# A change to a kernel

A Trainium2 kernel in raw Bass. Each change is traced through the code before it is run; then its result is given, and at the end why.

## The inputs

The reference program's inputs, by name, type and shape:

~~~text
x: float32 [3125, 128]
src: int32 [100000]
dst: int32 [100000]
edge_type_4: int32 [100000]
edge_weight: float32 [100000]
L0_gnn_W1w: float32 [128, 128]
L0_gnn_W1b: float32 [128]
L0_gnn_U1w: float32 [128, 128]
L0_gnn_U1b: float32 [128]
L0_gnn_W2w: float32 [128, 128]
L0_gnn_W2b: float32 [128]
L0_gnn_U2w: float32 [128, 128]
L0_gnn_U2b: float32 [128]
L0_gnn_W3w: float32 [128, 128]
L0_gnn_W3b: float32 [128]
L0_gnn_U3w: float32 [128, 128]
L0_gnn_U3b: float32 [128]
L0_gnn_bn_g: float32 [128]
L0_gnn_bn_b: float32 [128]
L0_gnn_m_w0: float32 [128, 128]
L0_gnn_m_b0: float32 [128]
L0_gnn_m_bng: float32 [128]
L0_gnn_m_bnb: float32 [128]
L0_gnn_m_w1: float32 [128, 128]
L0_gnn_m_b1: float32 [128]
L1_gnn_W: float32 [4, 128, 128]
L1_gnn_attn_src: float32 [4, 4, 32]
L1_gnn_attn_dst: float32 [4, 4, 32]
L1_gnn_bias: float32 [128]
L1_gnn_ln_gamma: float32 [128]
L1_gnn_ln_beta: float32 [128]
L2_gnn_q_w: float32 [128, 128]
L2_gnn_q_b: float32 [128]
L2_gnn_k_w: float32 [128, 128]
L2_gnn_v_w: float32 [128, 128]
L2_gnn_out_w: float32 [128, 128]
L2_gnn_out_b: float32 [128]
L2_gnn_g1: float32 [128]
L2_gnn_b1: float32 [128]
L2_gnn_lin1_w: float32 [512, 128]
L2_gnn_lin1_b: float32 [512]
L2_gnn_lin2_w: float32 [128, 512]
L2_gnn_lin2_b: float32 [128]
L2_gnn_g2: float32 [128]
L2_gnn_b2: float32 [128]
L3_gnn_Wm: float32 [257, 128]
L3_gnn_bm: float32 [128]
L3_gnn_W1: float32 [256, 128]
L3_gnn_b1: float32 [128]
L3_gnn_W2: float32 [128, 128]
L3_gnn_b2: float32 [128]
~~~

## The kernel

This version passes the check below. Parts that the changes do not touch are left out, as marked.

~~~python
from contextlib import ExitStack, contextmanager
import concourse.bass as bass
from concourse import mybir
F32 = mybir.dt.float32
F16 = mybir.dt.float16
BF16 = mybir.dt.bfloat16
I32 = mybir.dt.int32
ALU = mybir.AluOpType
ACT = mybir.ActivationFunctionType
AX = mybir.AxisListType
P = 128
N, D, E = 3125, 128, 100000
NB = -(-N // P)
# ... lines 14 to 17 left out
TURNS = 28
# ... lines 19 to 22 left out
RING = 4
# ... lines 24 to 27 left out
SIZES = [3, 2, 3, 2]
PER_HALF = len(SIZES)
# ... lines 30 to 33 left out
HOTS = 4
# ... lines 35 to 41 left out
BATCH = FOUND * P
# ... lines 43 to 69 left out
ROWS = ["L0_gnn_m_b1", "L1_gnn_bias", "L1_gnn_ln_gamma", "L1_gnn_ln_beta", "L2_gnn_q_b", "L3_gnn_bm", "L3_gnn_b2"]
# ... lines 71 to 74 left out
def hold(eng, sem, value):
    eng.wait_ge(sem, value)
    eng.nop(nofuse=True)
# ... lines 78 to 80 left out
    def sem(name):
        sems.append(nc.alloc_semaphore(f"{of}_{name}"))
        return sems[-1]
# ... lines 84 to 88 left out
def allocate(nc, ctx):
# ... lines 90 to 113 left out
    m.ones = sb("ones", [P, P])
# ... lines 115 to 125 left out
    m.arena = sb("arena", [P, ARENA])
    m.psum = ctx.enter_context(nc.psum_tensor("psum", [P, 8, 512], F32))
# ... lines 128 to 138 left out
    m.keys2 = dram("keys2", [T // HALF, NB * P], F16)
# ... lines 140 to 144 left out
        self.m, self.at = m, 0
# ... lines 146 to 160 left out
def setup_phase(nc, m, I):
    with phase(nc, "setup_phase") as sem:
# ... lines 163 to 201 left out
        hot_made = [sem(f"hot_made{h}") for h in range(2)]
# ... lines 203 to 217 left out
        with nc.Block() as block:
            @block.gpsimd
            def _(eng):
# ... lines 221 to 224 left out
                eng.memset(m.ones[:, :], 1.0).then_inc(const, 1)
# ... lines 226 to 259 left out
            def _(eng):
# ... lines 261 to 265 left out
                with eng.Fori(0, TURNS) as i:
                    eng.dma_start(lanes(m.seg_rows)[:, bass.ds(i * BODY, BODY), :].rearrange("p t f -> p (t f)"), zeros).then_inc(zeroed, 16)
# ... lines 268 to 281 left out
            def _(eng):
# ... lines 283 to 296 left out
                eng.activation(src_c, m.src[:, 0:T], ACT.Identity, bias=centre).then_inc(srcf_made, 1)
# ... lines 298 to 310 left out
                for r, name in enumerate(ROWS):
                    eng.dma_start(m.rows[:, r, :], I[name].partition_broadcast(P)).then_inc(l_small, 16)
# ... lines 313 to 315 left out
                eng.dma_start(m.edge_w[:, :], I["L3_gnn_Wm"][2 * D, :].partition_broadcast(P)).then_inc(l_small, 16)
                eng.wait_ge(l_small, 16 * SMALL)
            @block.tensor
            def _(eng):
# ... lines 320 to 322 left out
                for h in range(2):
                    eng.nop().then_inc(hot_free[h], 1)
                with eng.Fori(0, TURNS) as i:
                    for h in range(2):
                        eng.wait_ge(hot_made[h], 2 * i + 2)
# ... lines 328 to 339 left out
                eng.matmul(ps[:, 6, 64:64 + NB], m.ones[:, :], deg, start=True, stop=True).then_inc(cum_done, 1)
# ... lines 341 to 361 left out
            def _(eng):
# ... lines 363 to 381 left out
                with eng.Fori(0, TURNS) as i:
                    for h in range(2):
                        eng.wait_ge(hot_free[h], i + 1)
                        eng.tensor_tensor(hot_lo[h], spread(iota[:, 0:LOW], 1, [P, HALF, LOW]),
                                          spread(lo[:, bass.ds(i * BODY + h * HALF, HALF)], 2, [P, HALF, LOW]), ALU.is_equal).then_inc(hot_made[h], 1)
                        eng.tensor_tensor(hot_hi[h], spread(iota[:, 0:HIGH], 1, [P, HALF, HIGH]),
                                          spread(hi[:, bass.ds(i * BODY + h * HALF, HALF)], 2, [P, HALF, HIGH]), ALU.is_equal).then_inc(hot_made[h], 1)
# ... lines 389 to 446 left out
def grouped(g):
    first = (g // PER_HALF) * HALF + sum(SIZES[:g % PER_HALF]) + g % PER_HALF
# ... lines 449 to 453 left out
def layer0_edges(nc, m, I):
    with phase(nc, "layer0_edges") as sem:
# ... lines 456 to 460 left out
        keys = [A(HALF, P, dt=F16) for _ in range(2)]
# ... lines 462 to 464 left out
        hot = [A(N + 1, dt=BF16)[:, 0:N] for _ in range(HOTS)]
# ... lines 466 to 475 left out
        first = sem("lane_first_row")
        landed = [sem(f"x_rows_landed{h}") for h in range(2)]
        keys_in = [sem(f"keys_landed{h}") for h in range(2)]
# ... lines 479 to 485 left out
        hot_made, hot_by_scalar = sem("one_hots_made"), sem("one_hots_by_scalar")
        apart = sem("distances_made")
# ... lines 488 to 498 left out
        with nc.Block() as block:
            @block.sync
            def _(eng):
                def load(h, t):
                    eng.dma_start(xr[h], lanes(m.seg_rows)[:, t, :]).then_inc(landed[h], 16)
                def load_keys(h, t):
                    eng.dma_start(keys[h], m.src_lanes[t, :].rearrange("t l -> (t l)").partition_broadcast(P)).then_inc(keys_in[h], 16)
# ... lines 506 to 528 left out
            def _(eng):
                eng.indirect_dma_start(out=xr[1][:, HALF - 1, :], out_offset=None, in_=I["x"],
                                       in_offset=bass.IndirectOffsetOnAxis(ap=m.lane_first[:, 0:1], axis=0)).then_inc(first, 16)
# ... lines 532 to 534 left out
                with eng.Fori(0, TURNS) as i:
                    for g in range(GROUPS):
                        eng.wait_ge(kept, i * GROUPS + g + 2)
                        eng.wait_ge(ranked, (i * GROUPS + g + 1) * 2 + 1)
                        for k in range(len(grouped(g))):
# ... lines 540 to 542 left out
                            eng.nop(nofuse=True).then_inc(passed, 1)
# ... lines 544 to 548 left out
            def _(eng):
# ... lines 550 to 558 left out
                eng.engine_nop().then_inc(hot_made, 1)
                eng.wait_ge(first, 16)
# ... lines 561 to 578 left out
                def one_hot(i, n):
# ... lines 580 to 583 left out
                    eng.tensor_scalar(hot[n % HOTS], m.node_ids, of[:, CENTRED, s:s + 1], None, ALU.is_equal).then_inc(hot_made, 1)
                def group(i, g, started):
# ... lines 586 to 594 left out
                    eng.wait_ge(keys_in[h], 16 * i + 16)
# ... lines 596 to 609 left out
                def turn(i, started):
# ... lines 611 to 619 left out
                    eng.tensor_copy(keeps, m.keep[:, bass.ds(i * BODY, BODY)]).then_inc(staged, 1)
                    eng.tensor_copy(marks[:, SRC, :], m.src[:, bass.ds(i * BODY, BODY)]).then_inc(staged, 1)
# ... lines 622 to 630 left out
                last = TURNS - 1
# ... lines 632 to 638 left out
            def _(eng):
# ... lines 640 to 642 left out
                eng.nop().then_inc(summed, DEEP)
                eng.nop().then_inc(put, PLACED)
                eng.wait_ge(order_set, 1 + DEEP)
                def place(i, n):
# ... lines 647 to 649 left out
                    else:
                        eng.wait_ge(hot_made, turn_of * len(BY_VECTOR) + BY_VECTOR.index(k) + 2)
# ... lines 652 to 673 left out
            def _(eng):
                eng.nop().then_inc(weighed, 1)
                eng.nop().then_inc(kept, 1)
# ... lines 677 to 686 left out
                def one_hot(i, n):
# ... lines 688 to 690 left out
                    eng.activation(hot[n % HOTS], m.node_ids, ACT.Abs, bias=marks[:, CENTRED, s:s + 1], scale=-1.0).then_inc(apart, 1)
                    eng.wait_ge(apart, i * len(BY_SCALAR) + BY_SCALAR.index(n) + 1)
                    eng.activation(hot[n % HOTS], hot[n % HOTS], ACT.Relu, bias=m.ones[:, 0:1], scale=-1.0).then_inc(hot_by_scalar, 1)
                def turn(i, started):
                    eng.wait_ge(weighed, i * BODY + 1)
                    eng.activation(vals, m.val[:, bass.ds(i * BODY, BODY)], ACT.Copy).then_inc(vals_staged, 1)
                    eng.wait_ge(vals_staged, i + 1)
                    for g in range(GROUPS):
                        h, q = g // PER_HALF, g // 2
                        eng.wait_ge(summed, i * GROUPS + g + 1)
                        for k, s in enumerate(grouped(g)):
                            eng.wait_ge(carried, i * BODY + s + 2)
                            eng.activation(xv[g % DEEP][:, k, 0:D], xr[h][:, s % HALF, :], ACT.Copy, scale=vals[:, s:s + 1]).then_inc(weighed, 1)
# ... lines 704 to 707 left out
                        eng.activation(xp[q][:, g % 2, :], xr[h][:, s % HALF, :], ACT.Copy, scale=vals[:, s:s + 1]).then_inc(weighed, 1)
# ... lines 709 to 724 left out
    def __init__(self, eng, sem, start=0):
        self.eng, self.sem, self.n = eng, sem, start
# ... lines 727 to 741 left out
def layer0_nodes(nc, m, I):
    with phase(nc, "layer0_nodes") as sem:
# ... lines 744 to 749 left out
        bias = A(3)
        st_b = A(len(REALCH), 6)
        mv_b = A(2)
        sd_b, scale, shift = A(1), A(1), A(1)
# ... lines 754 to 794 left out
        with nc.Block() as block:
            @block.sync
            def _(eng):
                for k, name in enumerate(("L1_gnn_attn_src", "L1_gnn_attn_dst")):
                    eng.dma_start(attn[:, k, :], I[name].rearrange("r h d -> (r h d)").partition_broadcast(P)).then_inc(attn_in, 16)
# ... lines 800 to 884 left out
            def _(eng):
# ... lines 886 to 889 left out
                def gates(k):
                    at, n = CHUNKS[k]
                    eng.wait_ge(u_sum, k + 1)
                    eng.activation(uT[:, at:at + n], ps[:, u_bank(k), 0:n], ACT.Relu, bias=bias[:, 0:1]).then_inc(u_made, 1)
                    eng.wait_ge(r_sum, k + 1)
                    eng.activation(rT[:, at:at + n], ps[:, k, 0:n], ACT.Relu, bias=bias[:, 1:2]).then_inc(r_made, 1)
                eng.wait_ge(vec, 3)
                in_turns((turned_sum, gates))
                for k, (at, n) in enumerate(CHUNKS):
                    eng.wait_ge(f_sum, k + 1)
                    eng.activation(fT[:, at:at + n], ps[:, f_bank(k), 0:n], ACT.Tanh, bias=bias[:, 2:3]).then_inc(f_made, 1)
                eng.wait_ge(var1, 1)
                eng.activation(sd_b, mv_b[:, 1:2], ACT.Sqrt, bias=m.eps[:, 0:1]).then_inc(root1, 1)
                eng.wait_ge(scale1, 1)
                for k, (at, n) in enumerate(CHUNKS):
                    eng.activation(hT[:, at:at + n], oT[:, at:at + n], ACT.Relu, bias=shift, scale=scale).then_inc(h_made, 1)
                for k, (at, n) in enumerate(CHUNKS):
                    eng.wait_ge(g_sum, k + 1)
                    eng.activation(gT[:, at:at + n], ps[:, k % 2, 0:n], ACT.Identity, bias=c("L0_gnn_m_b0")).then_inc(g_made, 1)
                eng.wait_ge(var2, 1)
                eng.activation(sd_b, mv_b[:, 1:2], ACT.Sqrt, bias=m.eps[:, 0:1]).then_inc(root2, 1)
                eng.wait_ge(scale2, 1)
                for k, (at, n) in enumerate(CHUNKS):
                    eng.activation(h2T[:, at:at + n], gT[:, at:at + n], ACT.Relu, bias=shift, scale=scale).then_inc(h2_made, 1)
                def root(k):
                    b0, b1 = blocks(k)
                    eng.wait_ge(varn, k + 1)
                    eng.activation(sd_n[:, b0:b1], mv_n[:, b0:b1, 1], ACT.Sqrt, bias=m.eps[:, 0:1]).then_inc(rootn, 1)
# ... lines 918 to 1004 left out
        self.before = before
# ... lines 1006 to 1019 left out
    return eng.scalar_tensor_tensor(out=gap, in0=top, scalar=FLOOR, in1=e, op0=ALU.max, op1=ALU.subtract)
# ... lines 1021 to 1026 left out
IN_PSUM = 6
WEIGHED1 = 2
def layer1_edges(nc, m, I):
    with phase(nc, "layer1_edges") as sem:
# ... lines 1031 to 1036 left out
        apart = [apart_sb[:, t, :] if t < HALF - IN_PSUM else m.psum[:, 8 - HALF + t, :] for t in range(HALF)]
        feat = [A(HALF, HS) for _ in range(RING - 1)]
        W = HALF * HS
# ... lines 1040 to 1051 left out
        hot = [A(HALF, REL) for _ in range(2)]
# ... lines 1053 to 1059 left out
        exped, hot_made, masked, filled = sem("exponentials"), sem("relations_staged"), sem("features_apart"), sem("state_columns_filled")
# ... lines 1061 to 1065 left out
        def nth(i, k):
            return i * RING + k
        def half(i, k):
            return (i + k // RING, k % RING)
# ... lines 1070 to 1075 left out
        def edges(i, k):
            return bass.ds(i * (RING * HALF) + k * HALF, HALF)
        def inner(t):
            return t[:, :, 1:COLS].rearrange("p a t -> p t a")
        with nc.Block() as block:
            @block.sync
            def _(eng):
# ... lines 1083 to 1085 left out
                with eng.Fori(0, LOOPS) as i:
                    for k in range(RING):
                        hold(eng, summed, sums_before(i, k) + SUMS1)
                        hold(eng, filled, 2 * nth(i, k) + 4)
                        eng.dma_start(lanes(m.rows1)[:, edges(i, k), :], rows[k % 2]).then_inc(stored, 16)
                        hold(eng, stored, 16 * RING * i + 16 * k + 16)
                        eng.nop().then_inc(rows_free, 1)
            @block.gpsimd
            def _(eng):
                eng.indirect_dma_start(out=ed_first, out_offset=None, in_=m.dst1,
                                       in_offset=bass.IndirectOffsetOnAxis(ap=m.lane_first[:, 0:1], axis=0)).then_inc(ed_first_in, 16)
                with eng.Fori(0, LOOPS) as i:
                    for k in range(RING):
                        hold(eng, staged[k], i + 1)
                        hold(eng, masked, masked_before(i, k) - (RING - 1) * MASKED1)
                        hold(eng, direct, DIRECT * (nth(i, k) + 1))
# ... lines 1102 to 1105 left out
            def _(eng):
# ... lines 1107 to 1118 left out
                eng.nop().then_inc(masked, RING * MASKED1)
                eng.nop().then_inc(direct, DIRECT * RING)
# ... lines 1121 to 1124 left out
                def exponentials(i, k):
                    hold(eng, landed[k], 16 * HALF * (i + 1))
                    eng.activation(idx[k], m.src_rel[:, edges(i, RING + k)], ACT.Copy).then_inc(staged[k], 1)
                    hold(eng, scored, SCORES1 * nth(i, k) + SCORES1 + 1)
                    hold(eng, masked, masked_before(i, k) - MASKED1)
                    eng.activation(hot[k % 2], m.other_rel[:, edges(i, k), :], ACT.Relu, bias=m.ones[:, 0:1]).then_inc(hot_made, 1)
                    eng.activation(ex[k % 2], gap[k % 2], ACT.Exp, scale=-1.0).then_inc(exped, 1)
                    eng.activation(e[:, :, 0:1], fwd[:, :, HALF:COLS], ACT.Copy).then_inc(carried, 1)
                    stage_resets(*half(i, k + 2))
                def set_apart(i, k, ts):
                    for t in ts:
                        eng.wait_ge(summed, sums_before(i, k) - SUMS1 + OLD1 + t + 1)
                        for r in range(REL):
                            eng.activation(apart[t][:, r * D:(r + 1) * D], feat[k][:, t, 0:D], ACT.Copy, scale=hot[k % 2][:, t, r:r + 1]).then_inc(masked, 1)
                def turn(i, last):
                    for k in range(RING):
                        eng.wait_ge(hot_made, nth(i, k) + 1)
                        eng.wait_ge(weighed, weighed_before(i, k) + 2)
                        set_apart(i, k, range(APART // 2))
                        if k + 1 < RING or not last:
                            exponentials(*half(i, k + 1))
                        set_apart(i, k, range(APART // 2, APART))
                        hold(eng, summed, sums_before(i, k))
                        stage_keeps(*half(i, k + 1))
                        eng.wait_ge(rows_free, nth(i, k) + 1)
                        fill((k - 1) % RING)
                exponentials(0, 0)
                with eng.Fori(0, LOOPS - 1) as i:
# ... lines 1153 to 1157 left out
            def _(eng):
# ... lines 1159 to 1189 left out
                def score(i, k, step):
                    now = e[:, :, 1:COLS]
                    eng.wait_ge(scored, SCORES1 * nth(i, k) + step + 1)
                    if step == 0:
                        eng.wait_ge(landed[k], 16 * HALF * (i + 1))
                        eng.wait_ge(marks, nth(i, k) + 1)
# ... lines 1196 to 1201 left out
                    else:
                        if step == 3:
                            eng.wait_ge(carried, nth(i, k) + 1)
                        ins = maxima_step(eng, step - 2, resets[k % 2], e, fwd, top[k], gap[k % 2])
                    ins.then_inc(scored, 1)
                def weigh(i, k, step):
                    if step == 0:
                        eng.wait_ge(exped, nth(i, k) + 1)
# ... lines 1210 to 1214 left out
                def weigh_apart(i, k):
                    for t in range(APART, HALF):
                        ins = eng.tensor_tensor(apart[t].rearrange("p (r a d) -> p r a d", a=H1, d=D1),
# ... lines 1218 to 1220 left out
                def add_up(i, k, scores=True):
# ... lines 1222 to 1224 left out
                    eng.wait_ge(rows_free, nth(i, k) + 2)
                    eng.wait_ge(kept, 2 * nth(i, k) + 2)
# ... lines 1227 to 1231 left out
                    for j in range(HALF):
                        if j < APART:
                            eng.wait_ge(masked, masked_before(i, k) + REL * (j + 1))
                        elif j == APART:
                            eng.wait_ge(direct, DIRECT * (RING + nth(i, k) + 1))
                        v.wait()
                        v.put(eng.scalar_tensor_tensor(out=row[:, j, 0:SUM], in0=row[:, j - 1, 0:SUM] if j else old, scalar=keeps[h][:, j:j + 1],
                                                       in1=apart[j], op0=ALU.mult, op1=ALU.add))
                        if scores and j < SCORES1:
                            score(*half(i, k + 2), j)
                        if j == 1:
                            weigh_apart(i, k)
                        if scores and j >= HALF - 2:
                            weigh(*half(i, k + 2), j - (HALF - 2))
                    v.wait()
                    assert v.n == SUMS1
# ... lines 1248 to 1253 left out
                with eng.Fori(0, LOOPS - 1) as i:
# ... lines 1255 to 1258 left out
                eng.wait_ge(filled, 2 * nth(LOOPS, 0) + 2)
                f.then(eng.tensor_copy(m.lane_end[:, 0:R1], rows[1][:, HALF - 1, :]))
KEPT_AT = ARENA - NB * D
def carry_sums(nc, m, states, chunks, heads):
    with phase(nc, f"carry_sums_{heads}") as sem:
        A = Arena(m)
        W, C, H, DH = chunks * P, chunks, heads, P // heads
# ... lines 1266 to 1273 left out
        part = A(W + C * H)
        ps = m.psum
        assert A.at <= KEPT_AT
        kept_in = m.arena[:, KEPT_AT:KEPT_AT + NB * D].rearrange("p (b f) -> p b f", f=D)
        bias = m.rows[:, ROWS.index("L1_gnn_bias"), :]
# ... lines 1279 to 1287 left out
        with nc.Block() as block:
# ... lines 1289 to 1316 left out
            def _(eng):
# ... lines 1318 to 1359 left out
                for c in range(C):
                    v.put(eng.tensor_tensor(part[:, c * P:(c + 1) * P].rearrange("p (a d) -> p a d", d=DH),
                                            ps[:, 4 + c, 0:P].rearrange("p (a d) -> p a d", d=DH),
                                            spread(dm[:, 1, c * H:(c + 1) * H], 2, [P, H, DH]), ALU.mult))
                    v.put(eng.tensor_tensor(part[:, W + c * H:W + (c + 1) * H], head(c, ps[:, 4 + c, P:2 * P]), dm[:, 1, c * H:(c + 1) * H], ALU.mult))
                v.wait()
                v.put(eng.tensor_tensor(row[:, 0:W + C * H], row[:, 0:W + C * H], part, ALU.add))
# ... lines 1367 to 1369 left out
                if heads == H1:
                    v.then(eng.tensor_tensor(kept_in, m.xN[:, :, :], spread(bias, 1, [P, NB, D]), ALU.add))
def layer1_nodes(nc, m, I):
    with phase(nc, "layer1_nodes") as sem:
# ... lines 1374 to 1392 left out
        assert A.at <= KEPT_AT
# ... lines 1394 to 1406 left out
        with nc.Block() as block:
# ... lines 1408 to 1459 left out
            def _(eng):
# ... lines 1461 to 1464 left out
                def root(n, k):
                    b0, b1 = blocks(k)
                    eng.wait_ge(varn[n], k + 1)
                    eng.activation(sd_n[:, b0:b1], mv_n[:, b0:b1, 1], ACT.Sqrt, bias=m.eps[:, 0:1]).then_inc(rootn[n], 1)
# ... lines 1469 to 1472 left out
                def norm_behind(k):
                    b0, b1 = blocks(k)
                    eng.wait_ge(scaled, k + 1)
                    for b in range(b0, b1):
                        t = eng.activation(m.xN[:, b, :], y[:, b, :], ACT.Identity, bias=behind[:, b:b + 1], scale=sd_n[:, b:b + 1])
                    t.then_inc(x_made, 1)
                def keys_values(k):
# ... lines 1480 to 1482 left out
                    for h in range(2):
# ... lines 1484 to 1487 left out
                        else:
                            eng.nop().then_inc(kv_made, 1)
                in_turns((exponentials, None, lambda k: root(0, k), lambda k: root(1, k), norm_behind, turned, keys_values))
            @block.vector
            def _(eng):
                v = Steps(eng, vec)
                scale = float(D2) ** -0.5
                v.put(eng.tensor_tensor(shifted, m.xN[:, :, :], spread(r("L1_gnn_ln_beta"), 1, [P, NB, D]), ALU.add))
                v.put(eng.tensor_scalar(q_bias, r("L2_gnn_q_b"), scale, None, ALU.mult))
# ... lines 1497 to 1543 left out
                def queries(k):
                    b0, b1 = blocks(k)
                    eng.wait_ge(qkv_sum, k + 1)
                    eng.scalar_tensor_tensor(out=q2[:, b0:b1, :], in0=ps[:, 2 + k % 2, 0:CHUNKS[k][1]].rearrange("p (b f) -> p b f", f=D), scalar=scale,
                                             in1=spread(q_bias, 1, [P, b1 - b0, D]), op0=ALU.mult, op1=ALU.add).then_inc(q_made, 1)
                in_turns((exponents, relations, keep_sums, norm, scales, None, queries))
SCORES2 = 3 + 4
# ... lines 1551 to 1558 stand in the diff
        kv = [A(HALF, 2 * D) for _ in range(RING)]
        q = [A(HALF, D) for _ in range(2)]
        rows = [A(HALF, R2) for _ in range(2)]
        prod = A(HALF, D)
        used_up = m.wt[:, 0:8, :].rearrange("p a b -> p (a b)")
# ... lines 1564 to 1566 left out
        hot = A(NB * P, dt=BF16)
        KEYS = [(0, 13), (13, NB)]
        keys = [m.src_rel[:, 0:13 * P // 2].bitcast(F16), m.other_rel[:, :, :].rearrange("p t r -> p (t r)")[:, 0:(NB - 13) * P].bitcast(F16)]
        lanes_found = A(P, dt=F16)
        block_at, lane_ids = A(NB), A(1)
        found = m.psum[:, 2, 0:2 * D]
        tab = [kv[3 - c].rearrange("p t f -> p (t f)")[:, 0:(b - a) * 2 * D] for c, (a, b) in enumerate(KEYS)]
# ... lines 1574 to 1576 left out
        old = A(D + H2)
        all_keeps = A(D, COLS)
        keeps = [A(HALF) for _ in range(2)]
        resets = [used_up[:, 6 * H2 * COLS + h * (H2 * COLS + 1):6 * H2 * COLS + (h + 1) * (H2 * COLS + 1)] for h in range(2)]
        idx = [A(HALF, dt=I32) for _ in range(RING)]
# ... lines 1582 to 1588 stand in the diff
        begun = sem("buffers_begun")
        last_kept, in_psum = sem("last_queries_kept"), sem("queries_in_psum")
        scored, summed = sem("score_steps_of_this_half"), sem("sum_steps_of_this_half")
        scores_made, olds_made, sums_made = sem("halves_scored"), sem("old_sums_scaled"), sem("halves_summed")
        exped, filled = sem("exponentials"), sem("state_columns_filled")
# ... lines 1594 to 1598 left out
        def nth(i, k):
            return i * RING + k
        def half(i, k):
            return (i + k // RING, k % RING)
        def edges(i, k):
            return bass.ds(i * (RING * HALF) + k * HALF, HALF)
        with nc.Block() as block:
            @block.sync
# ... lines 1607 to 1623 stand in the diff
                        eng.nop().then_inc(rows_free, 1)
                for c, (a, b) in enumerate(KEYS):
                    eng.dma_start(tab[c].rearrange("p (b f) -> p b f", f=2 * D), m.table2.rearrange("(b p) f -> p b f", p=P)[:, a:b, :]).then_inc(tab_in[c], 16)
                for k in range(2):
                    load(0, k)
                eng.dma_start(lanes_found[0:HALVES, :], m.src_lanes[0:T, :].rearrange("(n t) l -> n t l", t=HALF)[:, HALF - 1, :]).then_inc(lanes_in, 16)
# ... lines 1630 to 1636 stand in the diff
                turn(LOOPS - 1, False, True)
            @block.gpsimd
            def _(eng):
                eng.indirect_dma_start(out=prod[:, 0, :], out_offset=None, in_=m.query2,
                                       in_offset=bass.IndirectOffsetOnAxis(ap=m.lane_first[:, 0:1], axis=0)).then_inc(q_first, 16)
                eng.iota(block_at, [[P, NB]], base=-HALF_N, channel_multiplier=0, allow_small_or_imprecise_dtypes=True).then_inc(ids_made, 1)
                eng.iota(lane_ids, [[0, 1]], base=0, channel_multiplier=-1, allow_small_or_imprecise_dtypes=True).then_inc(ids_made, 1)
# ... lines 1644 to 1650 left out
                gather(0, HALF)
                with eng.Fori(1, LOOPS) as i:
                    gather(i, HALF - 1)
            @block.tensor
# ... lines 1655 to 1672 stand in the diff
                def stage_marks(k, at):
                    eng.activation(resets[k % 2][:, 0:H2 * COLS].rearrange("p (a t) -> p a t", t=COLS)[:, :, 1:COLS],
                                   spread(m.reset[:, at], 1, [P, H2, HALF]), ACT.Copy).then_inc(marks, 1)
                    eng.activation(all_keeps[:, :, 1:COLS], spread(m.keep[:, at], 1, [P, D, HALF]), ACT.Copy).then_inc(marks, 1)
# ... lines 1677 to 1683 left out
                def split():
                    for c, (a, b) in enumerate(KEYS):
                        eng.wait_ge(tab_in[c], 16)
                        eng.activation(part_cols[0][:, a * 2 * D:b * 2 * D], tab[c], ACT.Copy).then_inc(high_made, 1)
# ... lines 1688 to 1699 stand in the diff
                    eng.activation(kv[k][:, HALF - 1, :], found, ACT.Copy).then_inc(found_in, 1)
                eng.wait_ge(begun, 6)
                stage_marks(0, edges(0, 0))
                eng.wait_ge(q_first, 16)
                keep_query(0, 0, prod[:, 0, :])
                eng.nop().then_inc(found_in, RING)
# ... lines 1706 to 1708 left out
                def turn(i, first, last):
                    for k in range(RING):
                        h = k % 2
                        hold(eng, landed[k], 16 * ((HALF - 1) * i + HALF))
# ... lines 1713 to 1720 stand in the diff
                        hold(eng, olds_made, nth(i, k) + 1)
                        eng.activation(keeps[h], m.keep[:, edges(i, k)], ACT.Copy).then_inc(kept, 1)
# ... lines 1723 to 1730 stand in the diff
                turn(LOOPS - 1, False, True)
            @block.vector
            def _(eng):
                f = Steps(eng, begun)
# ... lines 1735 to 1747 left out
                def score(i, k, step):
                    if step:
                        eng.wait_ge(scored, step)
                    else:
                        hold(eng, scores_made, nth(i, k) + 1)
# ... lines 1753 to 1757 left out
                    elif step == 1:
                        eng.wait_ge(landed[k], 16 * ((HALF - 1) * i + HALF))
                        eng.wait_ge(found_in, nth(i, k) + 1)
# ... lines 1761 to 1766 left out
                def add_up(i, k, scores=True):
# ... lines 1768 to 1779 left out
                    eng.nop(nofuse=True).then_inc(free[k], 1)
                    eng.nop(nofuse=True).then_inc(olds_made, 1)
                    eng.wait_ge(kept, i * RING + k + 1)
                    eng.wait_ge(filled, 2 * RING * i + 2 * k + 2)
                    for j in range(HALF):
# ... lines 1785 to 1787 left out
                        if scores and 2 <= j < 2 + SCORES2:
                            score(*half(i, k + 1), j - 2)
                    v.wait()
                    eng.nop(nofuse=True).then_inc(sums_made, 1)
                    assert v.n == SUMS2
                eng.wait_ge(ids_made, 2)
                eng.wait_ge(lanes_in, 16)
                eng.tensor_tensor(hot.bitcast(F16)[0:HALVES, :].rearrange("p (b l) -> p b l", l=P), spread(lanes_found[0:HALVES, :], 1, [HALVES, NB, P]),
                                  spread(block_at[0:HALVES, :], 2, [HALVES, NB, P]), ALU.subtract).then_inc(keys_made, 1)
                for c in range(2):
                    a, b = KEYS[c]
                    eng.wait_ge(high_made, c + 1)
                    eng.tensor_tensor(tab[c], tab[c], part_cols[0][:, a * 2 * D:b * 2 * D], ALU.subtract).then_inc(rest_made, 1)
                for c in range(2):
                    a, b = KEYS[c]
# ... lines 1803 to 1809 left out
                with eng.Fori(0, LOOPS - 1) as i:
# ... lines 1811 to 1815 left out
def layer2_nodes(nc, m, I):
    with phase(nc, "layer2_nodes") as sem:
# ... lines 1818 to 1831 left out
        sd_b, scale, shift = A(1), A(1), A(1)
# ... lines 1833 to 1857 left out
        with nc.Block() as block:
# ... lines 1859 to 1940 left out
            def _(eng):
# ... lines 1942 to 1949 left out
                def sums(k):
                    at, n = CHUNKS[k]
                    eng.wait_ge(o_sum, k + 1)
                    eng.activation(sT[:, at:at + n], ps[:, 2 + k % 2, 0:n], ACT.Identity, bias=c("L2_gnn_out_b")).then_inc(s_made, 1)
                in_turns((exponentials, None, values, sums))
                eng.wait_ge(var1, 1)
                eng.activation(sd_b, mv_b[:, 1:2], ACT.Sqrt, bias=m.eps[:, 0:1]).then_inc(root1, 1)
                eng.wait_ge(scale1, 1)
                for k, (at, n) in enumerate(CHUNKS):
                    eng.activation(bT[:, at:at + n], sT[:, at:at + n], ACT.Identity, bias=shift, scale=scale).then_inc(b_made, 1)
                for k, (at, n) in enumerate(CHUNKS):
                    if k >= 2:
                        eng.wait_ge(l2_sum, k - 1)
                    for j in range(FF):
                        eng.wait_ge(l1_sum, FF * k + j + 1)
                        eng.activation(hid[k % 2][:, j, 0:n], ps[:, j, 0:n], ACT.Identity, bias=m.lin1_b[:, j:j + 1]).then_inc(hid_made, 1)
                eng.wait_ge(var2, 1)
                eng.activation(sd_b, mv_b[:, 1:2], ACT.Sqrt, bias=m.eps[:, 0:1]).then_inc(root2, 1)
                eng.wait_ge(scale2, 1)
                for k, (at, n) in enumerate(CHUNKS):
                    eng.activation(sT[:, at:at + n], sT[:, at:at + n], ACT.Identity, bias=shift, scale=scale).then_inc(b2_made, 1)
                def root(k):
                    b0, b1 = blocks(k)
                    eng.wait_ge(varn, k + 1)
                    eng.activation(sd_n[:, b0:b1], mv_n[:, b0:b1, 1], ACT.Sqrt, bias=m.eps[:, 0:1]).then_inc(rootn, 1)
# ... lines 1975 to 1986 left out
            def _(eng):
# ... lines 1988 to 2023 left out
                def norm(var, root, scaled, gamma, beta):
# ... lines 2025 to 2028 left out
                    v.then(eng.tensor_tensor(scale, sd_b, c(gamma), ALU.mult))
                    v.then(eng.tensor_tensor(sd_b, mv_b[:, 0:1], scale, ALU.mult))
# ... lines 2031 to 2069 left out
def layer3_edges(nc, m, I):
    with phase(nc, "layer3_edges") as sem:
# ... lines 2072 to 2077 left out
        parts = [part.rearrange("p (b f) -> p b f", f=D) for part in part_cols]
        keys = A(BATCH, dt=F16)
        hot_cols = A(NB * BATCH, dt=BF16)
        hot = [hot_cols[:, b * BATCH:(b + 1) * BATCH] for b in range(NB)]
# ... lines 2082 to 2087 left out
        found = ps[:, 0:2, :].rearrange("p a c -> p (a c)")[:, 0:BATCH]
# ... lines 2089 to 2096 left out
        keys_in, hot_made, hot_used = sem("keys_landed"), sem("one_hots_made"), sem("one_hots_used")
# ... lines 2098 to 2106 left out
        with nc.Block() as block:
            @block.sync
            def _(eng):
                for k, (a, b) in enumerate(TAB_HALF):
                    eng.dma_start(tab[:, a:b, :], m.table3.rearrange("(b p) f -> p b f", p=P)[:, a:b, :]).then_inc(tab_in[k], 16)
                def load_keys(t):
                    eng.dma_start(keys, m.src_lanes[t, :].rearrange("t l -> (t l)").partition_broadcast(P)).then_inc(keys_in, 16)
                def store(i, h):
                    hold(eng, turned_back[h], i + 1)
                    eng.dma_start(lanes(m.rows3)[:, bass.ds(i * BODY + h * HALF, HALF), :], rows[h]).then_inc(stored[h], 16)
                for h in range(2):
                    eng.nop().then_inc(stored[h], 16)
                load_keys(bass.ds(BODY + BODY - FOUND, FOUND))
                store(0, 0)
                with eng.Fori(1, TURNS - 1) as i:
                    hold(eng, hot_made, i * NB)
                    load_keys(bass.ds(i * BODY + 2 * BODY - FOUND, FOUND))
# ... lines 2124 to 2131 left out
            def _(eng):
# ... lines 2133 to 2141 left out
                with eng.Fori(1, TURNS) as i:
# ... lines 2143 to 2147 left out
            def _(eng):
# ... lines 2149 to 2157 left out
                def next_indices(i, h, before):
                    hold(eng, landed[h], 16 * before)
                    eng.activation(idx[h], m.src[:, bass.ds(i * BODY + BODY + h * HALF, HALF)], ACT.Copy).then_inc(staged[h], 1)
                def scale(i, h, n):
                    eng.wait_ge(scanned, 2 * i + h + 1)
                    if h == 0:
                        eng.activation(act_vals, m.val[:, bass.ds(i * BODY, BODY)], ACT.Copy).then_inc(vals_staged, 1)
                        eng.wait_ge(vals_staged, i + 1)
                    for j in range(n):
                        s = h * HALF + j
                        t = eng.activation(by_edge[:, j + 1, :], m.edge_w[:, :], ACT.Copy, scale=act_vals[:, s:s + 1])
                    t.then_inc(scaled, 1)
                def spread_resets(i, h):
                    hold(eng, scanned, 2 * i + h)
                    eng.activation(resets[h][:, :, 1:HALF + 1],
                                   spread(m.reset[:, bass.ds(i * BODY + h * HALF, HALF)], 1, [P, D, HALF]), ACT.Copy).then_inc(spread_out[h], 1)
# ... lines 2174 to 2180 left out
                scale(0, 0, HALF)
                split()
                next_indices(0, 0, HALF)
                scale(0, 1, HALF)
# ... lines 2185 to 2187 left out
                with eng.Fori(1, TURNS) as i:
                    scale(i, 0, HALF)
# ... lines 2190 to 2193 left out
                    eng.activation(turned_rows, found, ACT.Copy).then_inc(evicted, 1)
                    next_indices(i, 0, i * HALF + HALF)
                    scale(i, 1, HALF - FOUND)
# ... lines 2197 to 2201 left out
            def _(eng):
                def block_sums(g, n, first=False, last=False):
                    for p, part in enumerate(part_cols):
                        for c, w in CHOPS:
                            t = eng.matmul(found[:, c:c + w], part[:, bass.ds(g * (TOGETHER * D) + n * D, D)],
                                           hot_cols[:, bass.ds(g * (TOGETHER * BATCH) + n * BATCH + c, w)],
                                           start=(first and p == 0), stop=(last and n == TOGETHER and p == 2))
                    t.then_inc(hot_used, 1)
                eng.nop().then_inc(turned, 1)
                eng.nop().then_inc(hot_used, NB)
                eng.wait_ge(low_made, 2)
                with eng.Fori(1, TURNS) as i:
                    eng.wait_ge(hot_made, i * NB - NB + 1)
                    block_sums(0, 0, first=True)
                    with eng.Fori(0, (NB - 1) // TOGETHER - 1) as g:
                        hold(eng, hot_made, i * NB - NB + g * TOGETHER + TOGETHER + 1)
                        for n in range(TOGETHER):
                            block_sums(g, 1 + n)
                    eng.wait_ge(hot_made, i * NB)
# ... lines 2221 to 2228 left out
            def _(eng):
# ... lines 2230 to 2244 left out
                def one_hot(k, b):
                    eng.wait_ge(keys_in, 16 * k)
                    eng.wait_ge(hot_used, k * NB - NB + b + 1)
                    eng.tensor_scalar(hot[b], keys, block_ids[:, b:b + 1], None, ALU.is_equal).then_inc(hot_made, 1)
                def half(i, h, n, before, hots):
                    eng.wait_ge(scanned, 2 * i + h + 1)
                    eng.wait_ge(landed[h], 16 * before)
                    eng.wait_ge(scaled, 2 * i + h + 1)
                    eng.tensor_tensor(by_edge[:, 1:n + 1, :], feat[h][:, 0:n, :], by_edge[:, 1:n + 1, :], ALU.add).then_inc(summed, 1)
                    eng.tensor_copy(by_edge[:, 0, :], maxima[1 - h][:, :, HALF]).then_inc(carried, 1)
                    if n < HALF:
                        eng.wait_ge(turned, i + 1)
                        eng.wait_ge(vals_staged, i + 1)
                        for j in range(n, HALF):
                            s = h * HALF + j
                            eng.scalar_tensor_tensor(out=by_edge[:, j + 1, :], in0=m.edge_w[:, :], scalar=act_vals[:, s:s + 1],
                                                     in1=rows_found[:, j - n, :], op0=ALU.mult, op1=ALU.add).then_inc(found_summed, 1)
                    for hot_of in hots[:1]:
                        one_hot(*hot_of)
                    eng.wait_ge(spread_out[h], i + 1)
                    eng.wait_ge(carried, 2 * i + h + 1)
                    eng.wait_ge(summed, 2 * i + h + 2)
                    if n < HALF:
                        eng.wait_ge(found_summed, i * FOUND + 1)
                    eng.wait_ge(turned_back[h], i)
                    eng.tensor_tensor_scan(maxima[h].rearrange("p f t -> p (f t)"), resets[h].rearrange("p f t -> p (f t)"),
                                           msg, -BIG, ALU.add, ALU.max).then_inc(scanned, 1)
                    for hot_of in hots[1:]:
                        one_hot(*hot_of)
# ... lines 2274 to 2281 left out
                last = TURNS - 1
# ... lines 2283 to 2286 left out
def layer3_nodes(nc, m, I, result):
    with phase(nc, "layer3_nodes") as sem:
# ... lines 2289 to 2309 left out
        with nc.Block() as block:
# ... lines 2311 to 2366 left out
            def _(eng):
# ... lines 2368 to 2372 left out
                def relu(k):
                    at, n = CHUNKS[k]
                    eng.wait_ge(h_sum, k + 1)
                    eng.activation(hT[:, at:at + n], ps[:, 4 + k % 2, 0:n], ACT.Relu, bias=m.cols[:, b1:b1 + 1]).then_inc(h_made, 1)
                def root(k):
                    first, last = blocks(k)
                    eng.wait_ge(varn, k + 1)
                    eng.activation(sd_n[:, first:last], mv_n[:, first:last, 1], ACT.Sqrt, bias=m.eps[:, 0:1]).then_inc(rootn, 1)
# ... lines 2381 to 2453 left out
    arrays, I, outs = {}, {}, []
# ... lines 2455 to 2457 left out
        I[name] = nc.dram_tensor(f"in_{name}_dram", a.shape, _mybir.dt.from_np(a.dtype), kind="ExternalInput").ap()
# ... lines 2459 to 2465 left out
~~~

## The check

Each version is built for the chip and then run in the instruction-level simulator with its race detector on. The run must end, and the outputs must be finite and agree with the reference within bounds. A version can fail by a data race, a semaphore race, a deadlock, NaN or inf, wrong values, a read of memory that it has not written, or a refusal by the build. The simulator fills memory that was never written with NaN and refuses most reads of bytes that still belong to an earlier tile.

## Change 1, to the kernel above

~~~diff
--- before.py
+++ after.py
@@ -1551,8 +1551,8 @@
 OLD2 = 3
 SUMS2 = OLD2 + HALF
 HALVES = T // HALF
-SIX = 6
-assert (NB - 1) % SIX == 0
+BLOCKS = 3
+assert (NB - 1) % BLOCKS == 0
 def layer2_edges(nc, m, I):
     with phase(nc, "layer2_edges") as sem:
         A = Arena(m)
@@ -1582,7 +1582,8 @@
         SUM, MAX = D, D + H2
         q_first, q_in = sem("first_queries_landed"), [sem(f"queries_landed{k}") for k in range(2)]
         ids_made, lanes_in, keys_made, keys_stored = sem("block_ids_made"), sem("found_lanes_landed"), sem("keys_made"), sem("keys_stored")
-        keys_in, apart, hot_made = sem("keys_landed"), sem("keys_apart"), sem("one_hots_made")
+        keys_in, apart, hot_made = ([sem(f"{what}{c}") for c in range(2)] for what in ("keys_landed", "keys_apart", "one_hots_made"))
+        hot_read = sem("first_one_hots_read")
         found_made, found_in = sem("rows_found"), sem("found_rows_kept")
         tab_in = [sem(f"table_landed{c}") for c in range(2)]
         high_made, rest_made, mid_made, low_made = sem("high_parts"), sem("rests"), sem("middle_parts"), sem("low_parts")
@@ -1607,17 +1608,20 @@
             def _(eng):
                 def load(i, k):
                     eng.dma_start(q[k % 2], lanes(m.seg_rows)[:, edges(i, k), :]).then_inc(q_in[k % 2], 16)
-                def load_keys(at):
-                    for c, (a, b) in enumerate(KEYS):
-                        eng.dma_start(keys[c], m.keys2[at, a * P:b * P].rearrange("t l -> (t l)").partition_broadcast(P)).then_inc(keys_in, 16)
+                def load_keys(c, at):
+                    a, b = KEYS[c]
+                    eng.dma_start(keys[c], m.keys2[at, a * P:b * P].rearrange("t l -> (t l)").partition_broadcast(P)).then_inc(keys_in[c], 16)
                 def turn(i, first, last):
                     for k in range(RING):
                         hold(eng, in_psum, i * RING + k + 1)
                         if k < 2 or not last:
                             load(i, k + 2)
                         if (k >= 2 or not first) and (k < 1 or not last):
-                            hold(eng, apart, 2 * (nth(i, k) - 1))
-                            load_keys(bass.ds(i * RING + k + 3, 1))
+                            hold(eng, apart[1], nth(i, k) - 1)
+                            load_keys(1, bass.ds(i * RING + k + RING - 1, 1))
+                        if (k >= 1 or not first) and not last:
+                            hold(eng, apart[0], nth(i, k))
+                            load_keys(0, bass.ds(i * RING + k + RING, 1))
                         hold(eng, sums_made, nth(i, k) + 2)
                         eng.dma_start(lanes(m.rows2)[:, edges(i, k), :], rows[k % 2]).then_inc(stored, 16)
                         hold(eng, stored, 16 * RING * i + 16 * k + 16)
@@ -1630,7 +1634,8 @@
                 eng.wait_ge(keys_made, 1)
                 eng.dma_start(m.keys2, hot.bitcast(F16)[0:HALVES, :]).then_inc(keys_stored, 16)
                 eng.wait_ge(keys_stored, 16)
-                load_keys(bass.ds(RING, 1))
+                for c in range(2):
+                    load_keys(c, bass.ds(RING, 1))
                 turn(0, True, False)
                 with eng.Fori(1, LOOPS - 1) as i:
                     turn(i, False, False)
@@ -1655,18 +1660,26 @@
             def _(eng):
                 def block_sums(g, n, first=False, last=False):
                     for p, part in enumerate(part_cols):
-                        t = eng.matmul(found, hot[:, bass.ds(g * (SIX * P) + n * P, P)], part[:, bass.ds(g * (SIX * 2 * D) + n * 2 * D, 2 * D)],
-                                       start=(first and p == 0), stop=(last and n == SIX and p == 2))
+                        t = eng.matmul(found, hot[:, bass.ds(g * (BLOCKS * P) + n * P, P)], part[:, bass.ds(g * (BLOCKS * 2 * D) + n * 2 * D, 2 * D)],
+                                       start=(first and p == 0), stop=(last and n == BLOCKS and p == 2))
                     return t
                 eng.wait_ge(low_made, 2)
                 with eng.Fori(1, HALVES - RING + 1) as n:
-                    hold(eng, hot_made, n)
+                    hold(eng, found_in, n + RING - 1)
+                    hold(eng, hot_made[0], n)
                     block_sums(0, 0, first=True)
-                    with eng.Fori(0, (NB - 1) // SIX - 1) as g:
-                        for b in range(SIX):
+                    with eng.Fori(0, 12 // BLOCKS - 1) as g:
+                        for b in range(BLOCKS):
                             block_sums(g, 1 + b)
-                    for b in range(SIX):
-                        t = block_sums((NB - 1) // SIX - 1, 1 + b, last=True)
+                    for b in range(BLOCKS):
+                        t = block_sums(12 // BLOCKS - 1, 1 + b)
+                    t.then_inc(hot_read, 1)
+                    hold(eng, hot_made[1], n)
+                    with eng.Fori(12 // BLOCKS, 24 // BLOCKS - 1) as g:
+                        for b in range(BLOCKS):
+                            block_sums(g, 1 + b)
+                    for b in range(BLOCKS):
+                        t = block_sums(24 // BLOCKS - 1, 1 + b, last=True)
                     t.then_inc(found_made, 1)
             @block.scalar
             def _(eng):
@@ -1688,12 +1701,14 @@
                     for c, (a, b) in enumerate(KEYS):
                         eng.wait_ge(rest_made, c + 1)
                         eng.activation(part_cols[1][:, a * 2 * D:b * 2 * D], tab[c], ACT.Copy).then_inc(mid_made, 1)
-                def one_hots(i, k):
-                    eng.wait_ge(keys_in, 32 * (nth(i, k) - 3))
-                    for c, (a, b) in enumerate(KEYS):
-                        eng.activation(hot[:, a * P:b * P], keys[c], ACT.Abs, bias=lane_ids[:, 0:1]).then_inc(apart, 1)
-                    eng.wait_ge(apart, 2 * (nth(i, k) - 3))
-                    eng.activation(hot, hot, ACT.Relu, bias=m.ones[:, 0:1], scale=-1.0).then_inc(hot_made, 1)
+                def one_hots(c, f, started):
+                    a, b = KEYS[c]
+                    eng.wait_ge(keys_in[c], 16 * f)
+                    if started:
+                        eng.wait_ge(found_made if c else hot_read, f - 1)
+                    eng.activation(hot[:, a * P:b * P], keys[c], ACT.Abs, bias=lane_ids[:, 0:1]).then_inc(apart[c], 1)
+                    eng.wait_ge(apart[c], f)
+                    eng.activation(hot[:, a * P:b * P], hot[:, a * P:b * P], ACT.Relu, bias=m.ones[:, 0:1], scale=-1.0).then_inc(hot_made[c], 1)
                 def keep_found(i, k):
                     eng.wait_ge(found_made, nth(i, k) - 3)
                     eng.wait_ge(free[k], i + 1)
@@ -1713,8 +1728,6 @@
                         eng.activation(idx[k], m.src[:, edges(i, RING + k)], ACT.Copy).then_inc(staged[k], 1)
                         hold(eng, scores_made, nth(i, k) + 2)
                         eng.activation(ex[h], gap[h], ACT.Exp, scale=-1.0).then_inc(exped, 1)
-                        if (k >= 3 or not first) and (k < 3 or not last):
-                            keep_found(*half(i, k + 1))
                         stage_marks(k + 1, edges(i, k + 1))
                         if k + 1 < RING or not last:
                             keep_query(*half(i, k + 1), by_edge[:, HALF, :])
@@ -1723,8 +1736,12 @@
                         eng.wait_ge(rows_free, i * RING + k + 1)
                         eng.activation(rows[h][:, :, SUM:MAX], gap[h][:, :, 1:COLS].rearrange("p a t -> p t a"), ACT.Exp, scale=-1.0).then_inc(filled, 1)
                         eng.activation(rows[h][:, :, MAX:R2], top[h][:, :, 1:COLS].rearrange("p a t -> p t a"), ACT.Copy).then_inc(filled, 1)
+                        if (k >= 3 or not first) and (k < 3 or not last):
+                            keep_found(*half(i, k + 1))
                         if (k >= 2 or not first) and (k < 2 or not last):
-                            one_hots(*half(i, k + 2))
+                            one_hots(1, nth(i, k) - 1, not first or k > 2)
+                        if (k >= 1 or not first) and (k < 1 or not last):
+                            one_hots(0, nth(i, k), not first or k > 1)
                 turn(0, True, False)
                 with eng.Fori(1, LOOPS - 1) as i:
                     turn(i, False, False)
~~~

### Trace

1. The diff, hunk by hunk.
 - `SIX = 6` becomes `BLOCKS = 3`.
 - Semaphores `keys_in`, `apart` and `hot_made` become pairs, and `hot_read` is new.
 - Sync: `load_keys(c, at)` loads one key part. Two holds on `apart[c]` replace one, and the first load is split.
 - Tensor: gains a hold on `found_in`. The blocks are split at 12/13 with `hot_read` between, and `hot_made[1]` is held before the second part.
 - Scalar: `one_hots(c, f, started)` handles one part of `hot`. `keep_found` moves behind the two `filled` activations, and two `one_hots` calls follow it.

2. Constants. `HALF` is 10+4 = 14 from `SIZES` and `grouped`. 28 turns of 28 columns give T = 784, so `HALVES` = 56 and `LOOPS` = 14. Write m for `nth(i, k)` (0 to 55) and f for the fill number. The tensor loop `Fori(1, HALVES - RING + 1)` runs f = 1..52. `(NB - 1) % BLOCKS` is 24 % 3 = 0.

3. Are all 25 blocks multiplied once, with the right hot and table columns? The block is g*3+n in both operands. `block_sums(0, 0, first=True)` is block 0. `Fori(0, 3)` gives g = 0, 1, 2 and blocks 1..9. The tail g = 3 gives 10..12. `Fori(4, 7)` gives g = 4, 5, 6 and blocks 13..21. The tail g = 7 gives 22..24. `stop` is set only on block 24 with p == 2, and `start` only on block 0 with p == 0. Each block occurs once, and the split at 13 matches `KEYS = [(0, 13), (13, NB)]`.

4. Does the accumulation survive the hold in its middle? The written bits of bank 2 are cleared only by the first matmul of the fill. The later ones add, and a wait on the sequencer writes no PSUM. The PSUM page of the Trainium skill says that a matmul without the first flag adds where the bit is set. No other TensorE instruction in this phase stands in the group, so the sum is whole.

5. Which fills does each engine make?
 - `one_hots(0, nth(i, k), ...)`: from turn m = 1 to m = 52, so f = 1..52.
 - `one_hots(1, nth(i, k) - 1, ...)`: from m = 2 to m = 53, so f = 1..52.
 - `keep_found(*half(i, k + 1))`: from m = 3 to m = 54. It waits `found_made` ≥ (m+1)-3 = m-2, so 1..52.
 All agree with the tensor loop.

6. Do the loads match? Fill f takes keys row f+3; the first load is row 4 for both parts. Part 1 at sync turn m loads row m+3, which is fill m, for m = 2..52. Part 0 loads row m+4, which is fill m+1, for m = 1..51. The highest row is 55 for both, inside the 56 rows of `m.keys2`. Part 1 with m = 52 is i = 13, k = 0: `k < 1` holds, and 13*4+0+3 = 55. Every fill gets both rows.

7. Could a load overwrite keys still being read? For part 1, `hold(eng, apart[1], nth(i, k) - 1)` means Abs of fill m-1 has completed before fill m lands. For part 0, `hold(eng, apart[0], nth(i, k))` means Abs of fill m is done before fill m+1 lands. The Relu does not read `keys`. Abs itself waited `keys_in[c]` ≥ 16*f, so only one DMA per semaphore is in flight. The DMA page's warning on shared semaphores is met.

8. Could Abs overwrite `hot` while TensorE reads it?
 - Part 0 waits `hot_read` ≥ f-1. That increment sits on the last matmul of block 12, and matmuls complete in program order by the TensorE page of the Trainium skill, so blocks 0..12 of fill f-1 are done.
 - Part 1 waits `found_made` ≥ f-1, on the last matmul of block 24.
 - `started`: `one_hots(0, 1)` at m = 1 has k > 1 false, and no fill precedes it. `one_hots(0, 2)` at m = 2 has it true. `one_hots(1, 1)` at m = 2 is false and `one_hots(1, 2)` at m = 3 is true.
 For f = 1, `hot` is the source of the `m.keys2` store. Sync waits `keys_stored` ≥ 16 before either key load, and Abs waits on that load. The region is free.

9. Could the in-place Relu read before Abs lands? `eng.wait_ge(apart[c], f)` stands between them, and `hot_made[c]` is on the Relu. TensorE holds `hot_made[0]` before block 0 and `hot_made[1]` before block 13. Closed.

10. Could fill f start in bank 2 before ScalarE has read fill f-1? Formerly the order of `keep_found` before `one_hots` gave this; now part 0 of the next fill may be made earlier. `hold(eng, found_in, n + RING - 1)` needs f+3. `found_in` starts at 4, and the copy of fill f-1 raises it to 4+(f-1) = f+3. For f = 1 the value 4 comes from the initial increment alone. The hold closes it exactly.

11. Does the overlap create another PSUM bank conflict? ScalarE's `keep_query` used to lie between `keep_found` and `one_hots`, with TensorE idle; now it can overlap matmuls into bank 2. Where `by_edge` and the kept queries lie is in omitted lines. VectorE's own work on the halves already ran beside the matmuls, so placement in bank 2 is not indicated, but it stays a residual risk.

12. Is there a cycle at a middle turn, m = 20?
 - Scalar holds `scores_made` ≥ 22, which is half 20 scored inside `add_up` of 19. That needed `found_in` ≥ 21, raised at the end of turn 19.
 - Its `rows_free` ≥ 21 at most needs the store of half 19. Sync turn 19 first wants `apart[1]` ≥ 18 and `apart[0]` ≥ 19, both made at the end of scalar turn 19.
 - VectorE in `add_up` of 20 waits `kept` and `filled` ≥ 42, given before the moved `keep_found`. It then stops at score step 1 for `found_in` ≥ 22.
 - Scalar's `keep_found` of half 21 needs `found_made` ≥ 18: `hot_made[0]` 18 came in turn 18, `hot_made[1]` 18 in turn 19, and `found_in` ≥ 21 in turn 19. It raises `found_in` to 22 and VectorE goes on.
 - `one_hots(1, 19)` needs the part 1 keys of fill 19 (sync turn 19) and `found_made` ≥ 18, already met.
 - `one_hots(0, 20)` needs the part 0 keys of fill 20 (sync turn 19) and `hot_read` ≥ 19. TensorE fill 19 needs `found_in` ≥ 22, just raised, and `hot_made[0]` ≥ 19 from turn 19. It does not need `hot_made[1]` 19 before `hot_read`.
 No wait points forward.

13. The first trips. At m = 1 sync holds `apart[0]` ≥ 1, and scalar turn 1 makes it from row 4. At m = 2 `one_hots(0, 2)` needs `hot_read` ≥ 1: fill 1 has `found_in` 4 and `hot_made[0]` 1. At m = 3 `keep_found` needs `found_made` ≥ 1, and `hot_made[1]` reached 1 in turn 2. At m = 52 sync holds `apart[1]` ≥ 51, made in scalar turn 52. Nothing is left hanging in the last turn.

14. Does the later `keep_found` race with readers of `kv[k][:, HALF - 1, :]`? It keeps `free[k]` ≥ i+1, and the score's `found_in` ≥ nth+1 stands before its read at step 1. Only its position moved later, so neither guard weakens.

15. Resources and legality. SBUF does not grow. Four semaphores are added; the total cannot be formed from the printed lines but the growth is small. ScalarE activations on bf16 SBUF slices have the same form as before. The unpacked generator yields three lists, matching three names.

16. Weighing. The riskiest new access is the start of fill f in bank 2 against ScalarE's copy of fill f-1, closed by `hold(eng, found_in, n + RING - 1)`. Next is Abs on `hot` part 0 during a running fill, closed by the `hot_read` wait. No fault was met; the unseen PSUM placement is the remaining doubt. The forecast is that the version passes.

Verdict before the run: it passes the check (chance of passing: 88 in 100).

### Result

The version passed the check.

## Why change 1 passed

A near version failed with a data race:

~~~text
RaceCondition: Single-core race (core 0)
WRITE(arena) without proper synchronization with prior op READ(arena) which is PE instruction #6443, but this WRITE is only synchronized with PE instructions through #6440.
Prior Instruction I-7637 :  PE Matmult out=[dt.float32@psum_set+1024:[[4096, 128], [1, 256]]] in=[dt.bfloat16@xN_set:[[6400, 128], [1, 256]], dt.bfloat16@arena_set+60288:[[70080, 128], [1, 128]]] start_tensor_calc=False stop_tensor_calc=False tile_size=(128, 128) tile_position=(0, 0) 
[cut]
~~~

From that version to this one:

~~~diff
--- before.py
+++ after.py
@@ -1552,6 +1552,6 @@
 SUMS2 = OLD2 + HALF
 HALVES = T // HALF
-SIX = 6
-assert (NB - 1) % SIX == 0
+BLOCKS = 3
+assert (NB - 1) % BLOCKS == 0
 def layer2_edges(nc, m, I):
     with phase(nc, "layer2_edges") as sem:
@@ -1661,6 +1661,6 @@
                 def block_sums(g, n, first=False, last=False):
                     for p, part in enumerate(part_cols):
-                        t = eng.matmul(found, hot[:, bass.ds(g * (SIX * P) + n * P, P)], part[:, bass.ds(g * (SIX * 2 * D) + n * 2 * D, 2 * D)],
-                                       start=(first and p == 0), stop=(last and n == SIX and p == 2))
+                        t = eng.matmul(found, hot[:, bass.ds(g * (BLOCKS * P) + n * P, P)], part[:, bass.ds(g * (BLOCKS * 2 * D) + n * 2 * D, 2 * D)],
+                                       start=(first and p == 0), stop=(last and n == BLOCKS and p == 2))
                     return t
                 eng.wait_ge(low_made, 2)
@@ -1669,14 +1669,16 @@
                     hold(eng, hot_made[0], n)
                     block_sums(0, 0, first=True)
-                    with eng.Fori(0, 2) as g:
-                        for b in range(SIX):
-                            t = block_sums(g, 1 + b)
-                    eng.nop().then_inc(hot_read, 1)
+                    with eng.Fori(0, 12 // BLOCKS - 1) as g:
+                        for b in range(BLOCKS):
+                            block_sums(g, 1 + b)
+                    for b in range(BLOCKS):
+                        t = block_sums(12 // BLOCKS - 1, 1 + b)
+                    t.then_inc(hot_read, 1)
                     hold(eng, hot_made[1], n)
-                    with eng.Fori(2, (NB - 1) // SIX - 1) as g:
-                        for b in range(SIX):
+                    with eng.Fori(12 // BLOCKS, 24 // BLOCKS - 1) as g:
+                        for b in range(BLOCKS):
                             block_sums(g, 1 + b)
-                    for b in range(SIX):
-                        t = block_sums((NB - 1) // SIX - 1, 1 + b, last=True)
+                    for b in range(BLOCKS):
+                        t = block_sums(24 // BLOCKS - 1, 1 + b, last=True)
                     t.then_inc(found_made, 1)
             @block.scalar
~~~

The split allows part 0 of `hot` to be rewritten while the same fill's second part is still being multiplied. The fragile point is therefore what `hot_read` proves. Here `t.then_inc(hot_read, 1)` sits on the last matmul of block 12, and ScalarE waits `hot_read` ≥ f-1 before its Abs. The PSUM and TensorE pages supply the rule: an increment on an engine instruction fires at its completion, and matmuls complete in program order. Blocks 0 to 12 are then read.

The near version had `eng.nop().then_inc(hot_read, 1)` after a `Fori`. The PSUM page says a `nop` waits only for earlier instructions to be dispatched, not to complete. The message agrees: a WRITE(arena) is synchronized only through PE #6440, while the READ is #6443. The prior matmul writes psum+1024 (bank 2, `found`), reads 128 bf16 columns of the arena, and has its stop flag false. The gap of three equals the three `part_cols` matmuls of one block. The writer is not named; likely it is the Abs on part 0.

Peeling the last group out of the loop gives a `t` outside it to carry the increment. `BLOCKS = 3` makes the peeled tails short. Block coverage stays 0 to 24.

The trace in hindsight. The forecast was right. Step 8 decided it: it puts `hot_read` on the last matmul of block 12 and cites in-order completion. Step 10 closes the other real risk, bank 2 against the copy of fill f-1, with f+3 on both sides. The fill ranges 1 to 52, row 55 and the middle trip's 18, 19, 21 and 22 recount correctly. Step 12's "needs the store of half 19" rests on the starting value of `rows_free`, which is left out; step 11's bank placement rests on left-out lines and a guess. The pass settles for the simulator that the first hides no cycle: no deadlock was reported. Nothing here was run on a chip.

To carry over. When a TensorE operand buffer is handed back in the middle of a group of matmuls, check that the release increment sits on the last matmul reading it, or on a later one, and not on a following `nop` with no wait or drain before it, which signals only dispatch.
